# Graph network forward pass: GIN, mean, two attention, five SAGE layers

A Trainium2 kernel in raw Bass, and a series of changes to it. Each change is traced through the code, then its result is given.

`program` first turns the edge list into a dense matrix of edge counts, `k.C`, and then runs its phases one after another: `gin_nodes`, `mean_layer`, two attention layers and `sage_layers`. Nodes are padded to 25 tiles of 128, and most phases walk them in 5 strips of 5 tiles. Inside a phase each engine has its own function under `nc.Block()`: Sync moves strips, Tensor multiplies into PSUM, Scalar does copies, `Exp`, `Relu` and `Sqrt`, and Vector does most of the remaining elementwise work and the reductions. Counting semaphores order the engines, and order Vector against itself, often through `Chain`, which waits after each instruction. Between phases, `free_sems` clears the semaphores of the finished phase, followed by an empty `nc.Block()`.

## The inputs

The reference program's inputs, by name, type and shape:

~~~text
x: float32 [3125, 128]
src: int32 [103125]
dst: int32 [103125]
edge_attr_16: float32 [103125, 16]
edge_weight: float32 [103125]
L0_gnn_W1: float32 [128, 128]
L0_gnn_b1: float32 [128]
L0_gnn_W2: float32 [128, 128]
L0_gnn_b2: float32 [128]
L0_gnn_eps: float32 []
L1_gnn_W1: float32 [128, 128]
L1_gnn_b1: float32 [128]
L1_gnn_W2: float32 [128, 128]
L1_gnn_b2: float32 [128]
L2_gnn_W1: float32 [128, 128]
L2_gnn_att_src1: float32 [8, 16]
L2_gnn_att_dst1: float32 [8, 16]
L2_gnn_b1: float32 [128]
L2_gnn_W2: float32 [128, 128]
L2_gnn_att_src2: float32 [1, 128]
L2_gnn_att_dst2: float32 [1, 128]
L2_gnn_b2: float32 [128]
L3_gnn_Ws: float32 [5, 128, 128]
L3_gnn_bs: float32 [5, 128]
L3_gnn_ews: float32 [5, 128, 16]
L3_gnn_ebs: float32 [5, 128]
~~~

## The kernel

This version passes the check below. Parts that the changes do not touch are left out, as marked.

~~~python
from contextlib import ExitStack
import concourse.bass as bass
from concourse import mybir
F32 = mybir.dt.float32
BF16 = mybir.dt.bfloat16
I16 = mybir.dt.int16
I32 = mybir.dt.int32
ALU = mybir.AluOpType
ACT = mybir.ActivationFunctionType
AX_X = mybir.AxisListType.X
P = 128
N_NODES = 3125
N_EDGES = 103125
D = 128
FE = 16
TILES = -(-N_NODES // P)
NP = TILES * P
STRIP = 5
STRIPS = TILES // STRIP
SW = STRIP * P
BANK = 512
CPG = 4
GROUPS = -(-N_EDGES // (CPG * P))
CHUNKS = GROUPS * CPG
E_PAD = CHUNKS * P
NO_NODE = 4095
CB = 448
CBANKS = 7
CW = CB * CBANKS
AGG = D + FE + 1
HEADS = 8
HC = D // HEADS
LAYERS = 5
LN_EPS = 1e-5
SLOPE = 0.2
FAR = 1.0e30
BIG = 3.0e38
assert CW >= N_NODES and TILES % STRIP == 0 and 2 * P >= GROUPS > P
class Memory:
    def __init__(self, nc, ctx, phase):
        self.nc, self.ctx, self.phase, self.sems = nc, ctx, phase, []
        ctx.callback(self.free_sems)
    def sb(self, name, shape, dtype):
        return self.ctx.enter_context(self.nc.sbuf_tensor(f"{self.phase}_{name}", shape, dtype))
    def ps(self, name, shape, dtype=F32):
        return self.ctx.enter_context(self.nc.psum_tensor(f"{self.phase}_{name}", shape, dtype))
    def sem(self, name):
        self.sems.append(self.nc.alloc_semaphore(f"{self.phase}_{name}"))
        return self.sems[-1]
    def free_sems(self):
        if self.sems:
            self.nc.clear_and_free_semaphores(self.sems)
            with self.nc.Block():
                pass
class Chain:
    def __init__(self, eng, sem, before=0):
        self.eng, self.sem, self.n, self.before = eng, sem, 0, before
    def __call__(self, ins):
        self.n += 1
        ins.then_inc(self.sem, 1)
        self.eng.wait_ge(self.sem, self.before + self.n)
def mid(row, n):
    p, w = row.shape
    return row.unsqueeze(1).broadcast_to([p, n, w])
def last(cols, n):
    p, k = cols.shape
    return cols.unsqueeze(2).broadcast_to([p, k, n])
def halves(w):
    return [(0, BANK), (BANK, w)]
def edge_tables(nc, a, k):
    with ExitStack() as ctx:
        m = Memory(nc, ctx, "tab")
# ... lines 73 to 94 left out
        with nc.Block() as block:
            @block.sync
            def _(sp):
                for n in names:
                    rows = a[n].rearrange("(g e) -> g e", e=CPG * P)
                    sp.dma_start(raw[n, 0][:, :], rows[0:low]).then_inc(loaded, 16)
                    sp.dma_start(raw[n, 1][0:high, :], rows[low:GROUPS]).then_inc(loaded, 16)
                sp.wait_ge(ranges, 1)
                sp.dma_start(k.ranges_dram, lohi_i[:, :]).then_inc(moved, 16)
# ... lines 104 to 124 left out
            def _(dve):
# ... lines 126 to 131 left out
                for h in (0, 1):
                    v = val["dst", h][0:size[h], :]
                    dve.tensor_reduce(ext[0:size[h], 2 * h:2 * h + 1], v, AX_X, ALU.min)
                    dve.tensor_reduce(ext[0:size[h], 2 * h + 1:2 * h + 2], v, AX_X, ALU.max).then_inc(cast, 1)
                link = Chain(dve, chain)
                dve.wait_ge(iotas, 1)
# ... lines 138 to 152 left out
                for i, (n, h) in enumerate([(n, h) for n in names for h in (0, 1)]):
                    dve.wait_ge(turned, i + 1)
                    s = size[h]
                    dst = k.table[n][:, :].rearrange("p (g q) -> p g q", q=CPG)[:, low * h:low * h + s, :]
                    dve.tensor_copy(dst, pT[:, i, 0:CPG * s].rearrange("p (q g) -> p g q", q=CPG)).then_inc(cast, 1)
                dve.wait_ge(cast, 12)
                dve.tensor_copy(k.src_i[:, :], k.table["src"][:, :])
            @block.tensor
            def _(pe):
# ... lines 162 to 171 left out
                for i, (n, h) in enumerate([(n, h) for n in names for h in (0, 1)]):
# ... lines 173 to 176 left out
                    ins.then_inc(turned, 1)
def build_counts(nc, a, k):
    with ExitStack() as ctx:
        m = Memory(nc, ctx, "cnt")
# ... lines 181 to 195 left out
        def tile_range(eng, t):
            return (eng.value_load(k.ranges[0:1, bass.ds(t * 2, 1)], min_val=0, max_val=GROUPS - 1),
                    eng.value_load(k.ranges[0:1, bass.ds(t * 2 + 1, 1)], min_val=1, max_val=GROUPS))
        def counter(eng, name):
            r = eng.alloc_register(name)
            eng.reg_mov(r, 0)
            return r
        with nc.Block() as block:
            @block.gpsimd
            def _(pool):
                n = counter(pool, "pool_chunks")
                with pool.Fori(0, TILES) as t:
                    lo, hi = tile_range(pool, t)
                    with pool.Fori(lo, hi) as g:
                        c = pool.snap(n)
                        for q in range(CPG):
                            pool.wait_ge(rows_free, c + (q + 1))
                            pool.tensor_copy(row_idx[:, q:q + 1],
                                             k.src_i[:, bass.ds(g * CPG + q, 1)]).then_inc(idx_ready, 1)
                            pool.wait_ge(idx_ready, c + (q + 1))
                            pool.nop(nofuse=True)
# ... lines 217 to 309 left out
def strip_of(dram, i):
    return dram.rearrange("(s t p) f -> s p t f", t=STRIP, p=P)[bass.ds(i, 1)].rearrange("a p t f -> p (a t) f")
def flat(ap):
    return ap.rearrange("p t f -> p (t f)")
# ... lines 314 to 322 left out
NORM_LINKS = 6
def gin_nodes(nc, a, k):
    with ExitStack() as ctx:
# ... lines 326 to 341 left out
        with nc.Block() as block:
            @block.sync
            def _(sp):
# ... lines 345 to 350 left out
                with sp.Fori(0, STRIPS) as i:
                    sp.wait_ge(normed, i)
                    sp.wait_ge(eT_ready, i)
                    sp.dma_start(x[:, :, :], strip_of(a["x"], i)).then_inc(loaded, 16)
                    sp.dma_start(sums[:, :, :], strip_of(k.sums_dram.rearrange("t p f -> (t p) f"), i)
                                 ).then_inc(loaded, 16)
                    sp.wait_ge(normed, i + 1)
                    sp.dma_start(strip_of(k.x1, i), out[:, :, :]).then_inc(stored, 16)
                    sp.wait_ge(eT_ready, i + 1)
# ... lines 360 to 363 left out
            def _(dve):
                links = 4 + NORM_LINKS
                dve.wait_ge(consts, 16 * 5)
                dve.tensor_scalar(eps[:, :], eps[:, :], 1.0, None, ALU.add).then_inc(one_eps, 1)
                dve.wait_ge(one_eps, 1)
                with dve.Fori(0, STRIPS) as i:
# ... lines 370 to 381 left out
                    def act_link(ins):
                        ins.then_inc(var, 1)
                        dve.wait_ge(std, i + 1)
                    last_ins = normalize(link, act_link, dve, y[:, :, :], sq[:, :, :], st, v[:, :, :])
                    link(last_ins)
                    dve.wait_ge(stored, i * 16)
                    dve.tensor_copy(out[:, :, :], v[:, :, :]).then_inc(normed, 1)
                    assert link.n == links, link.n
            @block.scalar
# ... lines 391 to 419 left out
def split_features(nc, x_dram, parts, tag):
    with ExitStack() as ctx:
# ... lines 422 to 424 left out
        with nc.Block() as block:
            @block.sync
            def _(sp):
                with sp.Fori(0, STRIPS) as i:
                    sp.wait_ge(low, i)
                    sp.dma_start(x[:, :, :], strip_of(x_dram, i)).then_inc(loaded, 16)
            @block.scalar
# ... lines 432 to 440 left out
            def _(dve):
                with dve.Fori(0, STRIPS) as i:
                    dve.wait_ge(high, i + 1)
                    dve.tensor_tensor(x[:, :, :], x[:, :, :], parts[:, 0, bass.ds(i * STRIP, STRIP), :],
                                      ALU.subtract).then_inc(rest, 1)
                    dve.wait_ge(middle, i + 1)
                    dve.tensor_tensor(parts[:, 2, bass.ds(i * STRIP, STRIP), :], x[:, :, :],
                                      parts[:, 1, bass.ds(i * STRIP, STRIP), :], ALU.subtract).then_inc(low, 1)
def aggregate_strip(pe, pA, k, parts, i, begun):
    if not begun:
# ... lines 451 to 464 left out
def mean_layer(nc, a, k):
    with ExitStack() as ctx:
# ... lines 467 to 484 left out
        with nc.Block() as block:
            @block.sync
            def _(sp):
# ... lines 488 to 490 left out
                with sp.Fori(0, STRIPS) as i:
                    sp.wait_ge(normed, i)
                    sp.dma_start(x[:, :, :], strip_of(k.x1, i)).then_inc(loaded, 16)
                    sp.wait_ge(normed, i + 1)
                    sp.dma_start(strip_of(k.x2, i), out[:, :, :]).then_inc(stored, 16)
                sp.wait_ge(stored, 16 * STRIPS)
            @block.vector
            def _(dve):
# ... lines 499 to 502 left out
                dve.wait_ge(deg, 1)
                dve.tensor_scalar(rdeg[:, :], pD[:, 0:TILES], 1.0, None, ALU.max).then_inc(rdeg_ready, 1)
                dve.wait_ge(rdeg_ready, 1)
                dve.reciprocal(rdeg[:, :], rdeg[:, :]).then_inc(rdeg_ready, 1)
                dve.wait_ge(rdeg_ready, 2)
                dve.wait_ge(consts, 16 * 4)
                with dve.Fori(0, STRIPS) as i:
# ... lines 510 to 521 left out
                    def act_link(ins):
                        ins.then_inc(var, 1)
                        dve.wait_ge(std, i + 1)
                    dve.wait_ge(stored, i * 16)
                    normalize(link, act_link, dve, y[:, :, :], sq[:, :, :], st, out[:, :, :]).then_inc(normed, 1)
                    assert link.n == links, link.n
                with dve.Fori(0, TILES) as t:
# ... lines 529 to 572 left out
def gat_linear(nc, a, k, g):
    heads, hc, w_tab = g.heads, D // g.heads, D + g.heads
    with ExitStack() as ctx:
# ... lines 576 to 586 left out
        with nc.Block() as block:
            @block.sync
            def _(sp):
# ... lines 590 to 593 left out
                with sp.Fori(0, STRIPS) as i:
                    sp.wait_ge(turned, i)
                    sp.dma_start(x[:, :, :], strip_of(g.x, i)).then_inc(loaded, 16)
                    sp.wait_ge(tab_ready, i + 1)
                    sp.dma_start(g.table[:, bass.ds(i * STRIP, STRIP), :],
                                 tab[:, :, :, :].rearrange("p t h c -> p t (h c)")).then_inc(stored, 16)
                sp.wait_ge(stored, 16 * STRIPS)
            @block.scalar
            def _(act):
                act.wait_ge(ones_set, 1)
                with act.Fori(0, STRIPS) as i:
                    act.wait_ge(turned, i + 1)
                    nc.scalar.activation(xT[:, :], pT[:, 0:SW], ACT.Copy).then_inc(xT_ready, 1)
                    act.wait_ge(xh, i + 1)
                    act.wait_ge(stored, i * 16)
                    for c in range(STRIP):
                        ins = nc.scalar.activation(tab[:, c, :, 0:hc], pX[:, c * D:(c + 1) * D]
                                                   .rearrange("p (h c) -> p h c", h=heads), ACT.Copy)
                    ins.then_inc(tab_ready, 1)
            @block.vector
            def _(dve):
                dve.memset(tab[:, :, :, hc:hc + 1], 1.0).then_inc(ones_set, 1)
                dve.wait_ge(consts, 16 * 3)
                with dve.Fori(0, STRIPS) as i:
                    dve.wait_ge(tab_ready, i + 1)
                    link = Chain(dve, chain, i * 3)
                    for j in (0, 1):
                        link(dve.tensor_tensor(prod[:, j, :, :], pX[:, 0:SW].rearrange("p (t f) -> p t f", f=D),
                                               mid(att[:, j, :], STRIP), ALU.mult))
                    for j in (0, 1):
                        ins = dve.tensor_reduce(g.att[:, j, bass.ds(i * STRIP * heads, STRIP * heads)],
                                                prod[:, j, :, :].rearrange("p t (h c) -> p (t h) c", h=heads),
                                                AX_X, ALU.add)
                    link(ins)
                    dve.tensor_scalar(g.att[:, 4, bass.ds(i * STRIP * heads, STRIP * heads)],
                                      g.att[:, 0, bass.ds(i * STRIP * heads, STRIP * heads)], SLOPE, None,
                                      ALU.mult).then_inc(terms, 1)
            @block.tensor
            def _(pe):
                pe.wait_ge(consts, 16 * 3)
                with pe.Fori(0, STRIPS) as i:
# ... lines 635 to 638 left out
                    pe.wait_ge(xT_ready, i + 1)
                    pe.wait_ge(tab_ready, i)
                    pe.wait_ge(terms, i)
                    for c in range(STRIP):
                        ins = pe.matmul(pX[:, c * D:(c + 1) * D], xT[:, c * P:(c + 1) * P], w[:, :],
                                        start=True, stop=True)
                    ins.then_inc(xh, 1)
def store_rows(nc, k, g, shares, tag):
    heads = g.heads
# ... lines 648 to 654 left out
            def _(pe):
                for i, (j, _) in enumerate(shares):
                    by_head = g.att[:, j, :].rearrange("p (t h) -> p h t", h=heads)
                    for h in range(heads):
                        ins = pe.transpose(pT[:, i, h * P:(h + 1) * P], by_head[:, h, :], k.ident[:, :])
                ins.then_inc(turned, 1)
            @block.scalar
            def _(act):
                act.wait_ge(turned, 1)
                for i in range(len(shares)):
                    nc.scalar.activation(rows[:, i, :, :].rearrange("t h p -> t (h p)"),
                                         pT[:, i, 0:heads * P], ACT.Copy).then_inc(ready, 1)
            @block.sync
            def _(sp):
                for i, (_, dram) in enumerate(shares):
                    sp.wait_ge(ready, i + 1)
                    sp.dma_start(dram.rearrange("h (t p) -> t h p", p=P), rows[:, i, :, :]).then_inc(stored, 16)
                sp.wait_ge(stored, 16 * len(shares))
def gat_max(nc, k, g):
    heads = g.heads
    with ExitStack() as ctx:
        m = Memory(nc, ctx, f"max{g.n}")
        row = m.sb("row", [P, NP], F32)
        far = m.sb("far", [P, 2, NP], BF16)
        best = m.sb("best", [P, TILES * heads], F32)
        z = m.sb("z", [P, 2, TILES * heads], F32)
        scratch = m.ps("scratch", [P, NP])
        bias = m.sb("bias", [P, 1], F32)
        one = m.sb("one", [P, 1], F32)
        bias_set, loaded, far_ready, far_used, kept, chain = (
            m.sem(n) for n in ("bias_set", "loaded", "far_ready", "far_used", "kept", "chain"))
        steps = heads * TILES
        with nc.Block() as block:
            @block.sync
            def _(sp):
                with sp.Fori(0, heads) as h:
                    sp.wait_ge(far_used, h * TILES)
                    sp.dma_start(row[:, :], g.src_rows[bass.ds(h, 1), :].rearrange("a n -> (a n)")
                                 .partition_broadcast(P)).then_inc(loaded, 16)
            @block.scalar
            def _(act):
                act.wait_ge(bias_set, 1)
                def mask(n, t, slot):
                    nc.scalar.activation(far[:, slot, :], k.C[:, bass.ds(t, 1), :].rearrange("p a n -> p (a n)"),
                                         ACT.Relu, bias=bias[:, :], scale=-FAR).then_inc(far_ready, 1)
                with act.Fori(0, heads) as h:
                    with act.Fori(0, TILES // 2) as u:
                        for s in (0, 1):
                            n = h * TILES + u * 2 + s
                            if s == 0:
                                act.wait_ge(far_used, n)
                            else:
                                act.wait_ge(far_used, h * TILES + u * 2)
                            mask(n, u * 2 + s, s)
                    act.wait_ge(far_used, h * TILES + (TILES - 1))
                    mask(None, TILES - 1, 0)
            @block.vector
            def _(dve):
                dve.memset(bias[:, :], FAR).then_inc(bias_set, 1)
                def greatest(n, h, t, slot):
                    dve.wait_ge(far_ready, n + 1)
                    dve.wait_ge(kept, n)
                    dve.nop(nofuse=True)
                    dve.tensor_tensor_reduce(scratch[:, :], row[:, :], far[:, slot, :], 1.0, -BIG,
                                             ALU.subtract, ALU.max, one[:, :]).then_inc(far_used, 1)
                    dve.wait_ge(far_used, n + 1)
                    dve.tensor_copy(best[:, bass.ds(t * heads + h, 1)], one[:, :]).then_inc(kept, 1)
                with dve.Fori(0, heads) as h:
                    dve.wait_ge(loaded, h * 16 + 16)
                    dve.nop(nofuse=True)
                    with dve.Fori(0, TILES // 2) as u:
                        for s in (0, 1):
                            greatest(h * TILES + u * 2 + s, h, u * 2 + s, s)
                    greatest(h * TILES + (TILES - 1), h, TILES - 1, 0)
                dve.wait_ge(kept, steps)
                link = Chain(dve, chain)
                link(dve.tensor_tensor(z[:, 0, :], best[:, :], g.att[:, 1, :], ALU.add))
                link(dve.scalar_tensor_tensor(out=z[:, 1, :], in0=z[:, 0, :], scalar=SLOPE, in1=z[:, 0, :],
                                              op0=ALU.mult, op1=ALU.max))
                dve.tensor_tensor(g.att[:, 2, :], g.att[:, 1, :], z[:, 1, :], ALU.subtract)
                dve.scalar_tensor_tensor(out=g.att[:, 3, :], in0=g.att[:, 1, :], scalar=SLOPE, in1=z[:, 1, :],
                                         op0=ALU.mult, op1=ALU.subtract)
def turn_counts(nc, k, tag):
    with ExitStack() as ctx:
        m = Memory(nc, ctx, tag)
        pI = m.ps("pI", [P, STRIP, 2 * BANK], BF16)
        identb = m.sb("identb", [P, P], BF16)
        made, turned, upper, lower = m.sem("made"), m.sem("turned"), m.sem("upper"), m.sem("lower")
        d_turned, d_put = m.sem("d_turned"), m.sem("d_put")
        def block_of(r, c):
            return k.C[:, bass.ds(r, 1), bass.ds(c * P, P)].rearrange("p a n -> p (a n)")
        pairs = [(x, y) for y in range(1, STRIPS) for x in range(y)]
        with nc.Block() as block:
            @block.vector
            def _(dve):
                dve.tensor_copy(identb[:, :], k.ident[:, :]).then_inc(made, 1)
                for n, (x, y) in enumerate(pairs):
                    with dve.Fori(0, STRIP) as r:
                        dve.wait_ge(turned, r + (n * STRIP + 1))
                        dve.tensor_copy(k.C[:, y * STRIP:(y + 1) * STRIP, bass.ds((r + x * STRIP) * P, P)],
                                        pI[:, 0, 0:SW].rearrange("p (c n) -> p c n", n=P)).then_inc(upper, 1)
                with dve.Fori(0, STRIPS) as x:
                    dve.wait_ge(d_turned, x + 1)
                    for r in range(STRIP):
                        ins = dve.tensor_copy(k.C[:, bass.ds(x * STRIP + r, 1), bass.ds(x * SW, SW)]
                                              .rearrange("p a n -> p (a n)"), pI[:, r, 0:SW])
                    ins.then_inc(d_put, 1)
            @block.scalar
            def _(act):
                for n, (x, y) in enumerate(pairs):
                    with act.Fori(0, STRIP) as r:
                        act.wait_ge(turned, r + (n * STRIP + 1))
                        nc.scalar.activation(k.C[:, bass.ds(r + x * STRIP, 1), y * SW:(y + 1) * SW]
                                             .rearrange("p a n -> p (a n)"), pI[:, 1, 0:SW],
                                             ACT.Copy).then_inc(lower, 1)
            @block.tensor
            def _(pe):
                pe.wait_ge(made, 1)
                for n, (x, y) in enumerate(pairs):
                    with pe.Fori(0, STRIP) as r:
                        pe.wait_ge(upper, r + n * STRIP)
                        pe.wait_ge(lower, r + n * STRIP)
                        for c in range(STRIP):
                            pe.transpose(pI[:, 0, c * P:(c + 1) * P], block_of(r + x * STRIP, y * STRIP + c),
                                         identb[:, :])
                        for c in range(STRIP):
                            ins = pe.transpose(pI[:, 1, c * P:(c + 1) * P], block_of(y * STRIP + c, r + x * STRIP),
                                               identb[:, :])
                        ins.then_inc(turned, 1)
                pe.wait_ge(upper, len(pairs) * STRIP)
                pe.wait_ge(lower, len(pairs) * STRIP)
                with pe.Fori(0, STRIPS) as x:
                    pe.wait_ge(d_put, x)
                    for r in range(STRIP):
                        for c in range(STRIP):
                            ins = pe.transpose(pI[:, r, c * P:(c + 1) * P],
                                               block_of(x * STRIP + c, x * STRIP + r), identb[:, :])
                    ins.then_inc(d_turned, 1)
def gat_sums(nc, k, g, sums):
    heads, w1 = g.heads, D // g.heads + 1
    per_bank = min(STRIP, BANK // w1)
    with ExitStack() as ctx:
# ... lines 797 to 805 left out
        def acc_tile(slot, c):
            at = (c // per_bank) * BANK + (c % per_bank) * w1
            return acc[:, slot, at:at + w1]
        def each_step(eng, fn, h, j):
            first = h * (STRIPS * TILES) + j * TILES
            with eng.Fori(0, TILES // 2) as u:
                fn(first + u * 2, u * 2, 0, first + u * 2)
                fn(first + u * 2 + 1, u * 2 + 1, 1, first + u * 2)
            fn(first + (TILES - 1), TILES - 1, 0, first + (TILES - 2))
        def loads(h, j):
            return (h * (3 - j % 2) + (j // 2 + 1)) * 16
        with nc.Block() as block:
            @block.sync
            def _(sp):
                sp.dma_start(tab[:, :, :], g.table).then_inc(tab_in, 16)
                with sp.Fori(0, heads) as h:
                    for j in range(STRIPS):
                        n = h * (STRIPS * TILES) + max(0, j - 1) * TILES
                        sp.wait_ge(exps, n)
                        for x in (0, 1):
                            row = g.dst_rows[x][bass.ds(h, 1), j * SW:(j + 1) * SW].rearrange("a n -> (a n)")
                            sp.dma_start(shares[:, j % 2, x, :], row.partition_broadcast(P)
                                         ).then_inc(shares_in[j % 2][x], 16)
            @block.scalar
            def _(act):
                with act.Fori(0, heads) as h:
                    for j in range(STRIPS):
                        for x in (0, 1):
                            act.wait_ge(shares_in[j % 2][x], loads(h, j))
                        def step(n, s, slot, free):
                            act.wait_ge(steps_done, free)
                            act.nop(nofuse=True)
                            for x, term in ((0, 0), (1, 4)):
                                ins = nc.scalar.activation(e[:, slot, x, :], shares[:, j % 2, x, :], ACT.Exp,
                                                           bias=g.att[:, term, bass.ds(s * heads + h, 1)])
                            ins.then_inc(exps, 1)
                        each_step(act, step, h, j)
                        act.wait_ge(acc_ready, h * STRIPS + (j + 1))
                        for c in range(0, STRIP, per_bank):
                            c1 = min(STRIP, c + per_bank)
                            at = c // per_bank * BANK
                            ins = nc.scalar.activation(
                                sums[:, j * STRIP + c:j * STRIP + c1, bass.ds(h * w1, w1)],
                                acc[:, j % 2, at:at + (c1 - c) * w1].rearrange("p (t c) -> p t c", c=w1), ACT.Copy)
                        ins.then_inc(acc_out, 1)
            @block.vector
            def _(dve):
                with dve.Fori(0, heads) as h:
                    for j in range(STRIPS):
                        def step(n, s, slot, free):
                            dve.wait_ge(exps, n + 1)
                            dve.tensor_tensor(e[:, slot, 0, :], e[:, slot, 0, :], e[:, slot, 1, :],
                                              ALU.max).then_inc(larger, 1)
                            dve.wait_ge(larger, n + 1)
                            dve.scalar_tensor_tensor(
                                out=e[:, slot, 0, :], in0=e[:, slot, 0, :], scalar=BIG,
                                in1=k.C[:, bass.ds(s, 1), j * SW:(j + 1) * SW].rearrange("p a n -> p (a n)"),
                                op0=ALU.min, op1=ALU.mult).then_inc(weights, 1)
                        each_step(dve, step, h, j)
            @block.tensor
            def _(pe):
                pe.wait_ge(tab_in, 16)
                with pe.Fori(0, heads) as h:
                    for j in range(STRIPS):
                        pe.wait_ge(acc_out, h * STRIPS + max(0, j - 1))
                        for x in range(-(-STRIP // per_bank)):
                            pe.matmul(acc[:, j % 2, x * BANK:x * BANK + 1], k.zeros[:, :], k.zeros[:, 0:1],
                                      start=True, stop=False, skip_group_check=True)
                        def step(n, s, slot, free):
                            pe.wait_ge(weights, n + 1)
                            for c in range(STRIP):
                                ins = pe.matmul(acc_tile(j % 2, c), e[:, slot, 0, c * P:(c + 1) * P],
                                                tab[:, bass.ds(s, 1), bass.ds(h * w1, w1)].rearrange("p a c -> p (a c)"),
                                                start=False, stop=False, skip_group_check=True)
                            ins.then_inc(steps_done, 1)
# ... lines 881 to 883 left out
def gat_nodes(nc, a, k, g, sums):
    heads, hc = g.heads, D // g.heads
    with ExitStack() as ctx:
        m = Memory(nc, ctx, f"post{g.n}")
        b = m.sb("b", [P, D], F32)
        x, y, sq, out = (m.sb(n, [P, STRIP, D], F32) for n in ("x", "y", "sq", "out"))
        st = m.sb("st", [P, 3, STRIP], F32)
        rw = m.sb("rw", [P, STRIP * heads], F32)
        consts, loaded, chain, to_act, from_act, normed, stored = (
            m.sem(n) for n in ("consts", "loaded", "chain", "to_act", "from_act", "normed", "stored"))
        first = g.n == 1
        with nc.Block() as block:
            @block.sync
            def _(sp):
                sp.dma_start(b[:, :], a[f"b{g.n}_2"].partition_broadcast(P)).then_inc(consts, 16)
                with sp.Fori(0, STRIPS) as i:
                    sp.wait_ge(normed, i)
                    sp.dma_start(x[:, :, :], strip_of(k.x2, i)).then_inc(loaded, 16)
                    sp.wait_ge(normed, i + 1)
                    sp.dma_start(strip_of(g.out, i), out[:, :, :]).then_inc(stored, 16)
                sp.wait_ge(stored, 16 * STRIPS)
            @block.scalar
            def _(act):
                with act.Fori(0, STRIPS) as i:
                    act.wait_ge(to_act, i + 1)
                    if first:
                        nc.scalar.activation(sq[:, :, :], sq[:, :, :], ACT.Exp).then_inc(from_act, 1)
                    else:
                        nc.scalar.activation(st[:, 2, :], st[:, 1, :], ACT.Sqrt).then_inc(from_act, 1)
            @block.vector
            def _(dve):
                links = 3 + 1 if first else 4 + NORM_LINKS
                dve.wait_ge(consts, 16)
                with dve.Fori(0, STRIPS) as i:
                    link = Chain(dve, chain, i * links)
                    s4 = sums[:, bass.ds(i * STRIP, STRIP), :].rearrange("p t (h c) -> p (t h) c", h=heads)
                    link(dve.reciprocal(rw[:, :], s4[:, :, hc:hc + 1].rearrange("p h c -> p (h c)")))
                    link(dve.tensor_tensor(y[:, :, :].rearrange("p t (h c) -> p (t h) c", h=heads),
                                           s4[:, :, 0:hc], last(rw[:, :], hc), ALU.mult))
                    link(dve.tensor_tensor(y[:, :, :], y[:, :, :], mid(b[:, :], STRIP), ALU.add))
                    dve.wait_ge(loaded, i * 16 + 16)
                    def act_link(ins):
                        ins.then_inc(to_act, 1)
                        dve.wait_ge(from_act, i + 1)
                    if first:
                        act_link(dve.tensor_scalar(sq[:, :, :], y[:, :, :], 0.0, None, ALU.min))
                        link(dve.scalar_tensor_tensor(out=y[:, :, :], in0=y[:, :, :], scalar=0.0,
                                                      in1=sq[:, :, :], op0=ALU.max, op1=ALU.add))
                        dve.wait_ge(stored, i * 16)
                        dve.tensor_scalar(out[:, :, :], y[:, :, :], -1.0, None, ALU.add).then_inc(normed, 1)
                    else:
                        link(dve.tensor_tensor(y[:, :, :], y[:, :, :], x[:, :, :], ALU.add))
                        dve.wait_ge(stored, i * 16)
                        normalize(link, act_link, dve, y[:, :, :], sq[:, :, :], st, out[:, :, :]).then_inc(normed, 1)
                    assert link.n == links, link.n
def sage_layers(nc, a, k, out_dram):
    with ExitStack() as ctx:
# ... lines 941 to 960 left out
        def layers(eng, fn):
            with eng.Fori(0, LAYERS // 2) as u:
                fn(u * 2, 0, False)
                fn(u * 2 + 1, 1, False)
            fn(LAYERS - 1, 0, True)
        with nc.Block() as block:
            @block.sync
            def _(sp):
                def one(l, par, is_last):
                    at = bass.ds(l, 1)
                    sp.dma_start(w[:, par, :], a["Ws"][at].rearrange("a f d -> (a f) d")).then_inc(loaded, 16)
# ... lines 972 to 975 left out
                    for i in range(STRIPS):
                        sp.wait_ge(agg, l * STRIPS + i)
                        sp.dma_start(edges[:, :], k.edgeT[:, i * SW:(i + 1) * SW]).then_inc(edges_in, 16)
                        if is_last:
                            sp.wait_ge(normed, i)
                            sp.dma_start(x, strip_of(k.x3, i)).then_inc(x_in, 16)
                            if i:
                                sp.dma_start(strip_of(out_dram, i - 1), out).then_inc(stored, 16)
                layers(sp, one)
                sp.wait_ge(normed, STRIPS)
                sp.dma_start(strip_of(out_dram, STRIPS - 1), out).then_inc(stored, 16)
                sp.wait_ge(stored, 16 * STRIPS)
            @block.tensor
            def _(pe):
                def linear(l, par, i):
                    it = l * STRIPS + i
                    pe.wait_ge(aggT_ready, it + 1)
                    pe.wait_ge(y_ready, it)
                    for c in range(STRIP):
                        ins = pe.matmul(pO[:, c * P:(c + 1) * P], aggT[:, c * P:(c + 1) * P], w[:, par, :],
                                        start=True, stop=True)
                    ins.then_inc(lin, 1)
                def one(l, par, is_last):
                    pe.wait_ge(loaded, l * 64 + 64)
                    pe.transpose(pW[:, :], ew[:, par, :], k.ident[:, :]).then_inc(ew_turned, 1)
                    pe.wait_ge(ew_ready, l + 1)
                    pe.wait_ge(low, l * STRIPS)
                    for i in range(STRIPS):
                        pe.wait_ge(aggT_ready, l * STRIPS + max(0, i - 1))
                        pe.wait_ge(edges_in, (l * STRIPS + i) * 16 + 16)
                        for lo, hi in halves(SW):
# ... lines 1007 to 1014 left out
            def _(act):
                def one(l, par, is_last):
                    def split(i):
                        it = l * STRIPS + i
                        if is_last:
                            act.wait_ge(var, i + 1)
                            nc.scalar.activation(st[:, 2, :], st[:, 1, :], ACT.Sqrt).then_inc(std, 1)
                            return
                        act.wait_ge(y_ready, it + 1)
                        nc.scalar.activation(parts[:, 1 - par, 0, i * STRIP:(i + 1) * STRIP, :], y[:, :, :],
                                             ACT.Relu).then_inc(high, 1)
                        act.wait_ge(rest, it + 1)
                        nc.scalar.activation(parts[:, 1 - par, 1, i * STRIP:(i + 1) * STRIP, :], y[:, :, :],
                                             ACT.Copy).then_inc(middle, 1)
                    for i in range(STRIPS):
                        it = l * STRIPS + i
                        act.wait_ge(agg, it + 1)
                        act.wait_ge(lin, it)
                        nc.scalar.activation(aggT[:, :], pA[:, i % 2, 0:SW], ACT.Copy).then_inc(aggT_ready, 1)
                        if i:
                            split(i - 1)
                    split(STRIPS - 1)
                layers(act, one)
            @block.vector
            def _(dve):
                links = 1 + NORM_LINKS
                def one(l, par, is_last):
                    dve.wait_ge(ew_turned, l + 1)
                    dve.tensor_copy(ewT[0:FE, par, :], pW[:, :]).then_inc(ew_ready, 1)
                    for i in range(STRIPS):
                        it = l * STRIPS + i
                        dve.wait_ge(lin, it + 1)
                        dve.wait_ge(low, l * STRIPS if is_last else it)
                        if is_last:
                            dve.wait_ge(normed, i)
                        for c in range(STRIP):
                            ins = dve.scalar_tensor_tensor(
                                out=y[:, c, :], in0=pO[:, c * D:(c + 1) * D],
                                scalar=k.rdeg[:, i * STRIP + c:i * STRIP + c + 1], in1=b[:, par, :],
                                op0=ALU.mult, op1=ALU.add)
                        ins.then_inc(y_ready, 1)
                        if is_last:
                            link = Chain(dve, chain, i * links)
                            dve.wait_ge(y_ready, it + 1)
                            dve.wait_ge(x_in, i * 16 + 16)
                            link(dve.tensor_tensor(y[:, :, :], y[:, :, :], x, ALU.add))
                            def act_link(ins):
                                ins.then_inc(var, 1)
                                dve.wait_ge(std, i + 1)
                            if i:
                                dve.wait_ge(stored, i * 16)
                            normalize(link, act_link, dve, y[:, :, :], sq, st, out).then_inc(normed, 1)
                            assert link.n == links, link.n
                            continue
                        dve.wait_ge(high, it + 1)
                        dve.scalar_tensor_tensor(out=y[:, :, :], in0=y[:, :, :], scalar=0.0,
                                                 in1=parts[:, 1 - par, 0, i * STRIP:(i + 1) * STRIP, :],
                                                 op0=ALU.max, op1=ALU.subtract).then_inc(rest, 1)
                        dve.wait_ge(middle, it + 1)
                        dve.tensor_tensor(parts[:, 1 - par, 2, i * STRIP:(i + 1) * STRIP, :], y[:, :, :],
                                          parts[:, 1 - par, 1, i * STRIP:(i + 1) * STRIP, :],
                                          ALU.subtract).then_inc(low, 1)
                layers(dve, one)
def attention_layer(nc, a, k, n, heads, x_dram, out_dram):
    class G:
        pass
    g = G()
    g.n, g.heads, g.x, g.out = n, heads, x_dram, out_dram
    g.table = nc.dram_tensor(f"table{n}", [P, TILES, D + heads], F32).ap()
    g.src_rows = nc.dram_tensor(f"src_rows{n}", [heads, NP], F32).ap()
    g.dst_rows = [nc.dram_tensor(f"dst_rows{n}{x}", [heads, NP], F32).ap() for x in (0, 1)]
    with ExitStack() as ctx:
        m = Memory(nc, ctx, f"att{n}")
        g.att = m.sb("att", [P, 5, TILES * heads], F32)
        gat_linear(nc, a, k, g)
        store_rows(nc, k, g, [(0, g.src_rows)], f"srows{n}")
        gat_max(nc, k, g)
        store_rows(nc, k, g, [(2, g.dst_rows[0]), (3, g.dst_rows[1])], f"drows{n}")
        turn_counts(nc, k, f"turn{n}")
        sums = m.sb("sums", [P, TILES, D + heads], F32)
        gat_sums(nc, k, g, sums)
        gat_nodes(nc, a, k, g, sums)
def program(nc, a, out):
    class K:
        pass
    k = K()
    with ExitStack() as ctx:
        m = Memory(nc, ctx, "k")
        k.ranges_dram = nc.dram_tensor("ranges_dram", [TILES, 2], I32).ap()
        k.sums_dram = nc.dram_tensor("sums_dram", [TILES, P, AGG], F32).ap()
        k.edgeT = nc.dram_tensor("edgeT", [FE + 1, NP], F32).ap()
        k.x1, k.x2, k.h, k.x3 = (nc.dram_tensor(n, [NP, D], F32).ap() for n in ("x1", "x2", "h", "x3"))
        k.ident = m.sb("ident", [P, P], F32)
        k.zeros = m.sb("zeros", [P, P], BF16)
        k.rdeg = m.sb("rdeg", [P, TILES], F32)
        k.made = m.sem("made")
        k.C = m.sb("C", [P, TILES, NP], BF16)
        with ExitStack() as edge:
            me = Memory(nc, edge, "e")
            k.iota = me.sb("iota", [P, CW], I16)
            k.tile_base = me.sb("tile_base", [P, TILES], F32)
            k.table = {n: me.sb(f"table_{n}", [P, CHUNKS], F32) for n in ("src", "dst", "w")}
            k.src_i = me.sb("src_i", [P, CHUNKS], I32)
            k.ranges = me.sb("ranges", [1, 2 * TILES], I32)
            edge_tables(nc, a, k)
            build_counts(nc, a, k)
        gin_nodes(nc, a, k)
        mean_layer(nc, a, k)
        attention_layer(nc, a, k, 1, HEADS, k.x2, k.h)
        turn_counts(nc, k, "turn_back")
        attention_layer(nc, a, k, 2, 1, k.h, k.x3)
        sage_layers(nc, a, k, out)
def kernel(x, src, dst, edge_attr_16, edge_weight, L0_gnn_W1, L0_gnn_b1, L0_gnn_W2, L0_gnn_b2, L0_gnn_eps,
           L1_gnn_W1, L1_gnn_b1, L1_gnn_W2, L1_gnn_b2, L2_gnn_W1, L2_gnn_att_src1, L2_gnn_att_dst1, L2_gnn_b1,
           L2_gnn_W2, L2_gnn_att_src2, L2_gnn_att_dst2, L2_gnn_b2, L3_gnn_Ws, L3_gnn_bs, L3_gnn_ews, L3_gnn_ebs):
    import numpy as np
    from concourse import bacc
    from concourse.bass_utils import run_bass_kernel_spmd
    def padded(v, n, fill=0):
        v = np.asarray(v)
        return np.concatenate([v, np.full((n - v.shape[0],) + v.shape[1:], fill, v.dtype)])
    arrays = {
        "x": padded(x, NP),
        "src": padded(src, E_PAD),
        "dst": padded(dst, E_PAD, NO_NODE),
        "w": padded(edge_weight, E_PAD),
        "edge_attr": padded(edge_attr_16, E_PAD),
        "w1_0": L0_gnn_W1, "b1_0": L0_gnn_b1, "w2_0": L0_gnn_W2, "b2_0": L0_gnn_b2, "eps": L0_gnn_eps,
        "w1_1": L1_gnn_W1, "b1_1": L1_gnn_b1, "w2_1": L1_gnn_W2, "b2_1": L1_gnn_b2,
        "w1_2": L2_gnn_W1, "b1_2": L2_gnn_b1, "att_src1": L2_gnn_att_src1, "att_dst1": L2_gnn_att_dst1,
        "w2_2": L2_gnn_W2, "b2_2": L2_gnn_b2, "att_src2": L2_gnn_att_src2, "att_dst2": L2_gnn_att_dst2,
        "Ws": L3_gnn_Ws, "bs": L3_gnn_bs, "ews": L3_gnn_ews, "ebs": L3_gnn_ebs,
    }
    arrays = {n: np.ascontiguousarray(v) for n, v in arrays.items()}
    nc = bacc.Bacc("TRN2", target_bir_lowering=False, num_devices=1)
    a = {n: nc.dram_tensor(f"in_{n}", v.shape, mybir.dt.from_np(v.dtype), kind="ExternalInput").ap()
         for n, v in arrays.items()}
    out = nc.dram_tensor("out", [NP, D], F32, kind="ExternalOutput").ap()
    program(nc, a, out)
    r = run_bass_kernel_spmd(nc, [{f"in_{n}": v for n, v in arrays.items()}], core_ids=[0])
    return r.results[0]["out"][:N_NODES]
~~~

## The check

Each version is built for the chip and then run in the instruction-level simulator with its race detector on. The run must end, and the outputs must be finite and agree with the reference within bounds. A version can fail by a data race (a PSUM bank conflict among them), a semaphore race, a deadlock, NaN or inf, wrong values, a read of memory that it has not written, or a refusal by the build. The simulator fills memory that was never written with NaN and refuses most reads of bytes that still belong to an earlier tile.

## Change 1, to the kernel above

This one passes the check and is taken as given; some later changes start from it.

~~~diff
--- before.py
+++ after.py
@@ -1094,7 +1094,7 @@
         sums = m.sb("sums", [P, TILES, D + heads], F32)
         gat_sums(nc, k, g, sums)
         gat_nodes(nc, a, k, g, sums)
-def program(nc, a, out):
+def program(nc, a, out, dbg=None, given=None):
     class K:
         pass
     k = K()
~~~

## Change 2, on top of change 1

~~~diff
--- before.py
+++ after.py
@@ -50,8 +50,6 @@
     def free_sems(self):
         if self.sems:
             self.nc.clear_and_free_semaphores(self.sems)
-            with self.nc.Block():
-                pass
 class Chain:
     def __init__(self, eng, sem, before=0):
         self.eng, self.sem, self.n, self.before = eng, sem, 0, before
@@ -1109,21 +1107,26 @@
         k.rdeg = m.sb("rdeg", [P, TILES], F32)
         k.made = m.sem("made")
         k.C = m.sb("C", [P, TILES, NP], BF16)
-        with ExitStack() as edge:
-            me = Memory(nc, edge, "e")
-            k.iota = me.sb("iota", [P, CW], I16)
-            k.tile_base = me.sb("tile_base", [P, TILES], F32)
-            k.table = {n: me.sb(f"table_{n}", [P, CHUNKS], F32) for n in ("src", "dst", "w")}
-            k.src_i = me.sb("src_i", [P, CHUNKS], I32)
-            k.ranges = me.sb("ranges", [1, 2 * TILES], I32)
-            edge_tables(nc, a, k)
-            build_counts(nc, a, k)
+        if given:
+            given(nc, k)
+        else:
+            with ExitStack() as edge:
+                me = Memory(nc, edge, "e")
+                k.iota = me.sb("iota", [P, CW], I16)
+                k.tile_base = me.sb("tile_base", [P, TILES], F32)
+                k.table = {n: me.sb(f"table_{n}", [P, CHUNKS], F32) for n in ("src", "dst", "w")}
+                k.src_i = me.sb("src_i", [P, CHUNKS], I32)
+                k.ranges = me.sb("ranges", [1, 2 * TILES], I32)
+                edge_tables(nc, a, k)
+                build_counts(nc, a, k)
         gin_nodes(nc, a, k)
         mean_layer(nc, a, k)
         attention_layer(nc, a, k, 1, HEADS, k.x2, k.h)
         turn_counts(nc, k, "turn_back")
         attention_layer(nc, a, k, 2, 1, k.h, k.x3)
         sage_layers(nc, a, k, out)
+        if dbg:
+            dbg(nc, k)
 def kernel(x, src, dst, edge_attr_16, edge_weight, L0_gnn_W1, L0_gnn_b1, L0_gnn_W2, L0_gnn_b2, L0_gnn_eps,
            L1_gnn_W1, L1_gnn_b1, L1_gnn_W2, L1_gnn_b2, L2_gnn_W1, L2_gnn_att_src1, L2_gnn_att_dst1, L2_gnn_b1,
            L2_gnn_W2, L2_gnn_att_src2, L2_gnn_att_dst2, L2_gnn_b2, L3_gnn_Ws, L3_gnn_bs, L3_gnn_ews, L3_gnn_ebs):
~~~

The change drops the empty `nc.Block()` that followed `clear_and_free_semaphores` in `free_sems`, and puts the edge phase of `program` under `given` with a closing `dbg` hook. Two things are to be checked: whether every engine is ordered behind the clear before a later phase waits on or increments a reused semaphore, and whether a call without `given` and `dbg` emits the same phases in the same order.

`Memory` registers `free_sems` first on the phase's `ExitStack`, so the clear is emitted after the `nc.Block()` of `edge_tables` has closed. `build_counts` can then take its semaphores from the freed ones. The close of a Block is what joins the engines: `store_rows` transposes `g.att` on the Tensor engine with no wait on the Vector writes of `gat_max`. The deleted empty Block was the only join between a clear and the next phase.

Pool's first wait, `pool.wait_ge(rows_free, c + (q + 1))` with `c` and `q` at 0, asks for 1, and nothing Pool issues ahead of it raises `rows_free`. Those first counts come from another engine, and the phases raise semaphores from several engines, so whichever one issues the clear, another can raise a reused semaphore with no order behind it. Each engine has its own stream, ordered only by semaphores. The count can land before the clear and be lost.

Without `given` and `dbg`, `program` takes the `else` branch and the phases keep their order. That place holds, but the reused semaphore is raised with nothing ordering it behind its clear.

Verdict: it fails with a semaphore race.

Result: the version failed with a semaphore race.

~~~text
SemaphoreRace: Activation (I-528) increments semaphore 101:cnt_rows_free from 0 to 4 but is not ordered after Pool (I-171), which cleared it: on hardware the increment may land before that and be discarded.
~~~

## Change 3, to the kernel above

~~~diff
--- before.py
+++ after.py
@@ -726,7 +726,7 @@
                         for s in (0, 1):
                             greatest(h * TILES + u * 2 + s, h, u * 2 + s, s)
                     greatest(h * TILES + (TILES - 1), h, TILES - 1, 0)
-                dve.wait_ge(kept, steps)
+                dve.wait_ge(far_used, steps)
                 link = Chain(dve, chain)
                 link(dve.tensor_tensor(z[:, 0, :], best[:, :], g.att[:, 1, :], ALU.add))
                 link(dve.scalar_tensor_tensor(out=z[:, 1, :], in0=z[:, 0, :], scalar=SLOPE, in1=z[:, 0, :],
~~~

The change makes the Vector engine's wait after the head loop of `gat_max` watch `far_used` instead of `kept` for the value `steps`. Two things are to be checked: whether the last `tensor_copy` into `best` has finished before the `tensor_tensor` that writes `z[:, 0, :]` reads it, and whether the last increment of `kept` is ordered before `free_sems` clears that semaphore.

Each `greatest` call issues two Vector instructions: the reduce raises `far_used`, then the `tensor_copy` into one column of `best` raises `kept`. In the first attention layer `steps` is 8 × 25 = 200. The final call has n = 199; it waits for `kept` at 199, and its own `dve.wait_ge(far_used, n + 1)` reaches 200 before its copy into column 24 × 8 + 7 = 199. The new `dve.wait_ge(far_used, steps)` asks for that same 200, so it says nothing about the 200th copy.

The `tensor_tensor` that follows reads all 200 columns of `best`, with no Vector operation in between. The Trainium skill's VectorE page says that the drain does not make a same-engine read after write safe without a semaphore. Column 199 can be read stale.

The last writes to `g.att` in `gat_max` carry no increment, yet `store_rows` reads them with no wait, so the close of the Block covers outstanding Vector work. The last `kept` increment therefore precedes `free_sems`; the unordered read of `best` remains.

Verdict: it fails with a data race.

Result: the version failed with a data race.

~~~text
RaceCondition: Single-core race (core 0)
READ(max1_best) without proper synchronization with prior op WRITE(max1_best) which is DVE instruction #2748, but this READ is only synchronized with DVE instructions through #2747.
Prior Instruction I-2107 : DVE TensorCopy out=[dt.float32@max1_best_set:R[DVE_tmp_2112][[200, 128], [1, 1]]] in=[dt.float32@max1_one_set:[[1, 128], [1, 1]]]  update:S[max1_kept]++1
Current Instruction I-2117 : DVE TensorTensor wait:S[max1_far_used]>=200 out=[dt.float32@max1_z_set:[[400, 128], [1, 200]]] in=[dt.float32@max1_best_set:[[200, 128], [1, 200]], dt.float32@att1_att_set+200:[[1000, 128], [1, 200]]] op=AluOpType.add  update:S[max1_chain]++1
~~~

## Change 4, to the kernel above

~~~diff
--- before.py
+++ after.py
@@ -615,7 +615,7 @@
                 dve.memset(tab[:, :, :, hc:hc + 1], 1.0).then_inc(ones_set, 1)
                 dve.wait_ge(consts, 16 * 3)
                 with dve.Fori(0, STRIPS) as i:
-                    dve.wait_ge(tab_ready, i + 1)
+                    dve.wait_ge(xh, i + 1)
                     link = Chain(dve, chain, i * 3)
                     for j in (0, 1):
                         link(dve.tensor_tensor(prod[:, j, :, :], pX[:, 0:SW].rearrange("p (t f) -> p t f", f=D),
~~~

The change makes the Vector engine in `gat_linear` start each strip on `xh`, raised by the matmuls, instead of `tab_ready`, raised by the Scalar engine's copies. Two things are to be checked: whether the Vector and Scalar reads of `pX` are kept from meeting in one PSUM bank, and whether the next strip's matmuls overwrite `pX` only after both readers have finished.

`pX[:, 0:SW]` is 640 fp32 columns on 128 partitions, and a 2 KiB bank holds 512. For strip 0 the fifth matmul raises `xh` to 1. The Scalar engine passes `act.wait_ge(xh, i + 1)`, then `act.wait_ge(stored, i * 16)`, which asks for 0, and copies five pieces of 128 columns out of `pX`. The Vector engine now passes on the same `xh` of 1, and its first product reads all 640 columns.

No semaphore stands between the two readers, and they name the same columns, hence the same banks and all four quadrants. The Trainium skill's PSUM page forbids two engines on one bank and quadrant at once, reads against reads included; the hardware does not arbitrate, and colliding reads mostly return wrong data.

For the next strip the Tensor engine waits for `tab_ready` and `terms` at `i`. `terms` rises only after the chain has waited out both products, and `tab_ready` is raised on the fifth copy. The overwrite is still guarded; the collision lies within a strip.

Verdict: it fails with a data race.

Result: the version failed with a data race.

~~~text
PsumBankConflict: PSUM bank conflict (core 0): Activation READ(lin1_pX) and the earlier DVE READ(lin1_pX) both use PSUM bank 2, partitions 0-31, and nothing orders them: the earlier instruction is DVE instruction #2123 and engine Activation is only synchronized with DVE instructions through #2122. Two engines may not access one 2048-byte PSUM bank within the same 32-partition quadrant at the same time, reads included and whether or not their bytes overlap (here partitions 0-127 on DVE and 0-127 on Activation): the bank is one single-ported RAM per partition and the hardware does not arbitrate. On trn2 the NEFF runs to completion and NRT reports TRAINIUM_NC_ERROR_TYPE_PSUM_COLLISION (NRT_EXEC_COMPLETED_WITH_ERR, code 1004), a colliding read can return corrupted data and a colliding Activation or DVE write is mostly dropped; measured for every pairing of a PE write, an Activation read or write and a DVE read or write in one block, clean across quadrants and across banks. Order the two with a semaphore wait, or put them on different banks. (neuron-cc's scheduler fences such pairs, in a pass concourse does not run; Tile serializes the accesses to each PSUM bank.)
[cut]
~~~

## Change 5, to the kernel above

~~~diff
--- before.py
+++ after.py
@@ -834,7 +834,6 @@
                             act.wait_ge(shares_in[j % 2][x], loads(h, j))
                         def step(n, s, slot, free):
                             act.wait_ge(steps_done, free)
-                            act.nop(nofuse=True)
                             for x, term in ((0, 0), (1, 4)):
                                 ins = nc.scalar.activation(e[:, slot, x, :], shares[:, j % 2, x, :], ACT.Exp,
                                                            bias=g.att[:, term, bass.ds(s * heads + h, 1)])
~~~

The change removes the `act.nop(nofuse=True)` that stood between the wait on `steps_done` and the two `Exp` activations in `gat_sums`. Two things are to be checked: whether the build accepts the register-valued wait directly ahead of an activation whose `bias` has a register-held offset, and whether that wait still holds both writes to `e[:, slot]` until the matmuls reading the slot have finished.

`free` is `first + u * 2` for a pair of steps, with `first` built from `h`, so the wait value comes from loop registers. The activation behind it has one register-held operand, `bias=g.att[:, term, bass.ds(s * heads + h, 1)]`; `e` and `shares` are sliced by Python integers. `gat_max` asks the same of this engine: `act.wait_ge(far_used, n)` stands directly ahead of an activation reading `k.C[:, bass.ds(t, 1), :]`. The second `Exp` takes its register-held bias with no nop directly ahead of it. Neither demand needs the nop, which moved no data.

`e` has two slots. The pair at `u` waits for `first + 2u`, which counts every step before the pair. Step 24 reuses slot 0 and waits for `first + 23`, which includes its previous reader, step 22; the next strip waits for `first + 25`. `steps_done` rises on a step's fifth matmul, and the Trainium skill's TensorE page has matmuls complete in program order. Tensor had waited on `weights`, so Vector's uses are over too. Scalar's queue is strict FIFO, so the second `Exp` stays behind the wait.

Verdict: it passes the check.

Result: the version passed the check.

## Change 6, on top of change 1

~~~diff
--- before.py
+++ after.py
@@ -38,20 +38,13 @@
 assert CW >= N_NODES and TILES % STRIP == 0 and 2 * P >= GROUPS > P
 class Memory:
     def __init__(self, nc, ctx, phase):
-        self.nc, self.ctx, self.phase, self.sems = nc, ctx, phase, []
-        ctx.callback(self.free_sems)
+        self.nc, self.ctx, self.phase = nc, ctx, phase
     def sb(self, name, shape, dtype):
         return self.ctx.enter_context(self.nc.sbuf_tensor(f"{self.phase}_{name}", shape, dtype))
     def ps(self, name, shape, dtype=F32):
         return self.ctx.enter_context(self.nc.psum_tensor(f"{self.phase}_{name}", shape, dtype))
     def sem(self, name):
-        self.sems.append(self.nc.alloc_semaphore(f"{self.phase}_{name}"))
-        return self.sems[-1]
-    def free_sems(self):
-        if self.sems:
-            self.nc.clear_and_free_semaphores(self.sems)
-            with self.nc.Block():
-                pass
+        return self.ctx.enter_context(self.nc.semaphore(f"{self.phase}_{name}"))
 class Chain:
     def __init__(self, eng, sem, before=0):
         self.eng, self.sem, self.n, self.before = eng, sem, 0, before
@@ -680,9 +673,8 @@
         z = m.sb("z", [P, 2, TILES * heads], F32)
         scratch = m.ps("scratch", [P, NP])
         bias = m.sb("bias", [P, 1], F32)
-        one = m.sb("one", [P, 1], F32)
-        bias_set, loaded, far_ready, far_used, kept, chain = (
-            m.sem(n) for n in ("bias_set", "loaded", "far_ready", "far_used", "kept", "chain"))
+        bias_set, loaded, far_ready, far_used, chain = (
+            m.sem(n) for n in ("bias_set", "loaded", "far_ready", "far_used", "chain"))
         steps = heads * TILES
         with nc.Block() as block:
             @block.sync
@@ -713,20 +705,16 @@
                 dve.memset(bias[:, :], FAR).then_inc(bias_set, 1)
                 def greatest(n, h, t, slot):
                     dve.wait_ge(far_ready, n + 1)
-                    dve.wait_ge(kept, n)
-                    dve.nop(nofuse=True)
                     dve.tensor_tensor_reduce(scratch[:, :], row[:, :], far[:, slot, :], 1.0, -BIG,
-                                             ALU.subtract, ALU.max, one[:, :]).then_inc(far_used, 1)
-                    dve.wait_ge(far_used, n + 1)
-                    dve.tensor_copy(best[:, bass.ds(t * heads + h, 1)], one[:, :]).then_inc(kept, 1)
+                                             ALU.subtract, ALU.max, best[:, bass.ds(t * heads + h, 1)]
+                                             ).then_inc(far_used, 1)
                 with dve.Fori(0, heads) as h:
                     dve.wait_ge(loaded, h * 16 + 16)
-                    dve.nop(nofuse=True)
                     with dve.Fori(0, TILES // 2) as u:
                         for s in (0, 1):
                             greatest(h * TILES + u * 2 + s, h, u * 2 + s, s)
                     greatest(h * TILES + (TILES - 1), h, TILES - 1, 0)
-                dve.wait_ge(kept, steps)
+                dve.wait_ge(far_used, steps)
                 link = Chain(dve, chain)
                 link(dve.tensor_tensor(z[:, 0, :], best[:, :], g.att[:, 1, :], ALU.add))
                 link(dve.scalar_tensor_tensor(out=z[:, 1, :], in0=z[:, 0, :], scalar=SLOPE, in1=z[:, 0, :],
@@ -834,7 +822,6 @@
                             act.wait_ge(shares_in[j % 2][x], loads(h, j))
                         def step(n, s, slot, free):
                             act.wait_ge(steps_done, free)
-                            act.nop(nofuse=True)
                             for x, term in ((0, 0), (1, 4)):
                                 ins = nc.scalar.activation(e[:, slot, x, :], shares[:, j % 2, x, :], ACT.Exp,
                                                            bias=g.att[:, term, bass.ds(s * heads + h, 1)])
@@ -1044,9 +1031,6 @@
                     for i in range(STRIPS):
                         it = l * STRIPS + i
                         dve.wait_ge(lin, it + 1)
-                        dve.wait_ge(low, l * STRIPS if is_last else it)
-                        if is_last:
-                            dve.wait_ge(normed, i)
                         for c in range(STRIP):
                             ins = dve.scalar_tensor_tensor(
                                 out=y[:, c, :], in0=pO[:, c * D:(c + 1) * D],
@@ -1109,21 +1093,26 @@
         k.rdeg = m.sb("rdeg", [P, TILES], F32)
         k.made = m.sem("made")
         k.C = m.sb("C", [P, TILES, NP], BF16)
-        with ExitStack() as edge:
-            me = Memory(nc, edge, "e")
-            k.iota = me.sb("iota", [P, CW], I16)
-            k.tile_base = me.sb("tile_base", [P, TILES], F32)
-            k.table = {n: me.sb(f"table_{n}", [P, CHUNKS], F32) for n in ("src", "dst", "w")}
-            k.src_i = me.sb("src_i", [P, CHUNKS], I32)
-            k.ranges = me.sb("ranges", [1, 2 * TILES], I32)
-            edge_tables(nc, a, k)
-            build_counts(nc, a, k)
+        if given:
+            given(nc, k)
+        else:
+            with ExitStack() as edge:
+                me = Memory(nc, edge, "e")
+                k.iota = me.sb("iota", [P, CW], I16)
+                k.tile_base = me.sb("tile_base", [P, TILES], F32)
+                k.table = {n: me.sb(f"table_{n}", [P, CHUNKS], F32) for n in ("src", "dst", "w")}
+                k.src_i = me.sb("src_i", [P, CHUNKS], I32)
+                k.ranges = me.sb("ranges", [1, 2 * TILES], I32)
+                edge_tables(nc, a, k)
+                build_counts(nc, a, k)
         gin_nodes(nc, a, k)
         mean_layer(nc, a, k)
         attention_layer(nc, a, k, 1, HEADS, k.x2, k.h)
         turn_counts(nc, k, "turn_back")
         attention_layer(nc, a, k, 2, 1, k.h, k.x3)
         sage_layers(nc, a, k, out)
+        if dbg:
+            dbg(nc, k)
 def kernel(x, src, dst, edge_attr_16, edge_weight, L0_gnn_W1, L0_gnn_b1, L0_gnn_W2, L0_gnn_b2, L0_gnn_eps,
            L1_gnn_W1, L1_gnn_b1, L1_gnn_W2, L1_gnn_b2, L2_gnn_W1, L2_gnn_att_src1, L2_gnn_att_dst1, L2_gnn_b1,
            L2_gnn_W2, L2_gnn_att_src2, L2_gnn_att_dst2, L2_gnn_b2, L3_gnn_Ws, L3_gnn_bs, L3_gnn_ews, L3_gnn_ebs):
~~~

The change takes semaphores from `nc.semaphore`, lets `tensor_tensor_reduce` write `best` directly, drops several waits and nops, and adds the `given` and `dbg` hooks. Two things are to be checked: whether `scratch` in `gat_max` and `y` in `sage_layers` are rewritten only after their previous accesses have finished, and whether each reused semaphore is zero for every engine before a later phase uses it.

In `gat_max` every reduce writes the whole of `scratch`, and `greatest` now holds one wait, `dve.wait_ge(far_ready, n + 1)`. At `u` = 0 of head 0, Scalar's two masks wait for `far_used` at 0 and at 0, so `far_ready` can reach 2 before the first reduce has finished. The reduce at n = 1 then passes with nothing ordering its write of `scratch` behind the write at n = 0. At n = 2 the mask needs `far_used` at 2, so it is the second reduce of each pair that lies open. No line of `gat_max` reads `scratch`, so this overlap alone spoils no value, but the race detector forbids it.

In `sage_layers` the next strip's write of `y` waits only on `lin`, not on the subtraction that raises `low`. That is a second fault, in the phase `program` runs last.

Semaphores now leave with the phase's `ExitStack`, after its Block has closed. Both `scratch` writes lie inside one phase, where no semaphore changes owner, so this race stands whatever happens there.

Verdict: it fails with a data race.

Result: the version failed with a data race.

~~~text
RaceCondition: Single-core race (core 0)
WRITE(max1_scratch) without proper synchronization with prior op WRITE(max1_scratch) which is DVE instruction #2149, but this WRITE is only synchronized with DVE instructions through #2148.
Prior Instruction I-1972 : DVE TENSOR_TENSOR_REDUCE_SUB_MAX out=[dt.float32@max1_scratch_set:[[3200, 128], [1, 3200]], dt.float32@max1_best_set:R[DVE_tmp_1970][[200, 128], [1, 1]]] in=[dt.float32@max1_row_set:[[3200, 128], [1, 3200]], dt.bfloat16@max1_far_set:[[6400, 128], [1, 3200]], -300000000000000000000000000000000000000, 1] isa_opcode=174 verify=True op_name=TENSOR_TENSOR_REDUCE_SUB_MAX rd1_en=True subdim=0 shape=CustomDveShape.TTSS imm2=0.0 row=1 perf_max=0 stateful=False 
[cut]
~~~
